# A change to a kernel

A Trainium2 kernel in raw Bass. Each change is traced through the code before it is run; then its result is given, and at the end why.

## The inputs

From the reference program:

~~~python
kernel_name = 'mk_macaron_d2_jaxref_r8_5f0de3'
~~~

The reference program's inputs, by name, type and shape:

~~~text
L0_attn_tokens: float32 [4, 512, 128]
L0_attn_norm_w: float32 [128]
L0_attn_Wq: float32 [128, 1024]
L0_attn_Wkv: float32 [128, 2048]
L0_attn_Wout: float32 [1024, 128]
L0_attn_Wg: float32 [128, 16]
L0_ffn_W1: float32 [512, 128]
L0_ffn_b1: float32 [512]
L0_ffn_W2: float32 [128, 512]
L0_ffn_b2: float32 [128]
L1_attn_ln_gamma: float32 [128]
L1_attn_ln_beta: float32 [128]
L1_attn_w_qkv: float32 [3072, 128]
L1_attn_w_out: float32 [128, 1024]
L1_attn_b_out: float32 [128]
L1_ffn_Wg: float32 [128, 8]
L1_ffn_bg: float32 [8]
L1_ffn_W1: float32 [8, 128, 512]
L1_ffn_W2: float32 [8, 512, 128]
L1_ffn_W3: float32 [8, 128, 512]
~~~

## The kernel

This version passes the check below. Parts that the changes do not touch are left out, as marked.

~~~python
import math
from contextlib import ExitStack
import concourse.bass as bass
from concourse import mybir
from concourse.bass import ds
F32 = mybir.dt.float32
F16 = mybir.dt.float16
BF16 = mybir.dt.bfloat16
I32 = mybir.dt.int32
U32 = mybir.dt.uint32
ALU = mybir.AluOpType
ACT = mybir.ActivationFunctionType
AX = mybir.AxisListType
PHASES = ("ffn", "attn0", "ffn", "moe", "attn1", "moe")
def macaron_block(nc: bass.Bass, ins, out, phases):
    tokens = ins["L0_attn_tokens"]
    NB, SEQ, D = tokens.shape
    P = 128
    TOK = NB * SEQ
    NT = TOK // P
    TPB = SEQ // P
    CH = 512
    NCH = TOK // CH
    TPC = CH // P
    INNER = ins["L0_attn_Wq"].shape[1]
    HEADS = ins["L0_attn_Wg"].shape[1]
    DH = INNER // HEADS
    PAIRS = HEADS // 2
    ITEMS = NB * PAIRS
    DFF = ins["L0_ffn_W1"].shape[0]
    FB = DFF // P
    EXPERTS, _, H = ins["L1_ffn_W1"].shape
    HB = H // P
    TOPK = 2
    ETILES = (TOPK * TOK + EXPERTS * (P - 1)) // P
    W_UP = 64.0
    LN_EPS = 1e-5
    RMS_EPS = 2.0 ** -23
    Q_UP = W_UP * DH ** -0.5
    EXP_LIFT = 4.0
    NEG = -1e30
    assert (P, CH, 2 * DH, TPC, TPB, HB) == (128, 512, 128, 4, 4, 4) and D == P
    ctx = ExitStack()
    with ctx:
        def sb(name, shape, dt):
            return ctx.enter_context(nc.sbuf_tensor(name, shape, dt))
        def sem(name):
            return ctx.enter_context(nc.semaphore(name))
        X = sb("X", [P, NT, D], F32)
        XN = sb("XN", [P, NT, D], F32)
        XTh = sb("XTh", [P, TOK], F16)
        XTl = sb("XTl", [P, TOK], F16)
        T32 = sb("T32", [P, CH], F32)
        ident = sb("ident", [P, P], F32)
        identh = sb("identh", [P, P], F16)
        identb = sb("identb", [P, P], BF16)
        mask_qk = sb("mask_qk", [P, CH], F32)
        mask_kq = sb("mask_kq", [P, P], BF16)
        ones32 = sb("ones32", [P, P], F32)
        onesh = sb("onesh", [P, P], F16)
        sel = sb("sel", [P, P], F16)
        before = sb("before", [P, P], F16)
        neghalf = sb("neghalf", [P, NT], F32)
        bst = sb("bst", [P, NT, 6], F32)
        mv = sb("mv", [P, NT, 2], F32)
        rstd = sb("rstd", [P, NT], F32)
        pw = sb("pw", [P, 4, NT], F32)
        b1c = sb("b1c", [P, FB], F32)
        b2h = sb("b2h", [P, D], F32)
        bout = sb("bout", [P, D], F32)
        normw = sb("normw", [P, 1], F32)
        gamma = sb("gamma", [P, 1], F32)
        beta = sb("beta", [P, 1], F32)
        bgate = sb("bgate", [P, EXPERTS], F32)
        F1 = sb("F1", [P, FB, P], F16)
        F2 = sb("F2", [P, FB, D], F16)
        fsm = sb("fsm", [P, 2, 4], F32)
        WQh = sb("WQh", [P, INNER], F16)
        WQl = sb("WQl", [P, INNER], F16)
# ... lines 80 to 101 left out
        ARENA = 19712
        GRING = 3
        arena = sb("arena", [P, ARENA], F32)
        used = [0]
        def carve(shape, dt):
            size = math.prod(shape)
            words = size if dt in (F32, I32, U32) else size // 2
            at = used[0]
            used[0] += words
            assert used[0] <= ARENA, used[0]
            v = arena[:, at:at + words]
            if dt != F32:
                v = v.bitcast(dt)
            names = "abcdef"[:len(shape)]
            if len(shape) > 1:
                v = v.rearrange(f"p ({' '.join(names)}) -> p {' '.join(names)}",
                                **{c: s for c, s in zip(names, shape)})
            return v
        h32 = carve([2, CH], F32)
        HH = carve([2, FB, CH], F16)
        HL = carve([2, FB, CH], F16)
        used[0] = 0
        RING = 4
        QKh = carve([RING, 2, CH], F16)
        QKl = carve([RING, 2, CH], F16)
        VH = carve([RING, TPB, 2, DH + 2], F16)
        VL = carve([RING, TPB, 2, DH], F16)
        PCOLS = 1280
        P32 = carve([2, PCOLS], F32)
        PH = carve([2, 2, PCOLS], F16)
        PL = carve([2, 2, PCOLS], F16)
        NM = carve([2, CH], F16)
        MX = carve([TPB, 2, DH], F16)
        O32 = carve([TPB, 2, DH], F32)
        OTh = carve([CH], F16)
        OTl = carve([CH], F16)
        osc = carve([2, 2, TPB], F32)
        masked = carve([2, CH], F32)
        MX_DONE = (0, 2, 6, 8)
        used[0] = 0
        XSs = carve([NT, TOPK, 2, D], F16)
        XSt = carve([ETILES, 2 * D], F16)
        Gy = XSs.rearrange("p a b c d -> p (a b c d)").bitcast(F32)
        used[0] = NT * TOPK * D + ETILES * D
        logits = carve([NT, EXPERTS], F32)
        top8 = carve([NT, 8], F32)
        idx8 = carve([NT, 8], U32)
        idxf = carve([TOPK, NT], F32)
        hot = carve([TOPK, NT, EXPERTS], F32)
        hoth = carve([NT, EXPERTS], F16)
        prod = carve([TOPK, NT, EXPERTS], F32)
        wts = carve([4, NT], F32)
        posf = carve([TOPK, NT], F32)
# ... lines 155 to 163 left out
        SA = carve([2, H], F32)
        G32 = carve([2, H], F32)
        GH = carve([GRING, HB, P], F16)
        GL = carve([GRING, HB, P], F16)
        YS = carve([2, D], F32)
        ps = ctx.enter_context(nc.psum_tensor("ps", [P, 8, CH], F32))
        x_sorted = nc.dram_tensor("x_sorted", (ETILES * P, 2 * D), F16).ap()
        y_sorted = nc.dram_tensor("y_sorted", (ETILES * P, D), F32).ap()
# ... lines 172 to 179 left out
        s_pool_step = sem("pool_step")
# ... lines 181 to 213 left out
        s_nm_ps = sem("nm_ps")
        s_nm_sb = sem("nm_sb")
        s_st_ps = sem("st_ps")
        s_ex_p = sem("ex_p")
# ... lines 218 to 246 left out
        def stored(m, parity):
            return m * ((ETILES + 1 - parity) // 2)
        def stepper(eng, chain):
            n = [0]
            def step(ins):
                n[0] += 1
                ins.then_inc(chain, 1)
                eng.wait_ge(chain, n[0])
            return step
# ... lines 256 to 284 left out
        NPIECE = len(pieces)
        def stage_as(i):
            src, cols = pieces[i][0], pieces[i][1]
            s = stage[:, i % 2, 0:cols]
            if len(src.shape) == 3:
                return s.rearrange("p (a b) -> p a b", a=src.shape[1])
            if len(src.shape) == 4:
                return s.rearrange("p (a b c) -> p a b c", a=src.shape[1], b=src.shape[2])
            return s
        LAGS = (0, 1, 2, 3, 4)
        def items(t):
            return tuple(t - lag if 0 <= t - lag < ITEMS else None for lag in LAGS)
        def seq_of(j):
            return j // PAIRS
        def run_items(body):
            for t in range(ITEMS + LAGS[-1]):
                body(t)
        MAX_UNITS = (((3, 0),), ((2, 0), (0, 3 * P)), ((1, 0),))
        EXP_UNITS = (((0, 0),), ((1, 0), (3, 3 * P)), ((2, 0),))
        UNIT_AT = (0, CH, 2 * CH)
        UNIT_W = (CH, CH, 2 * P)
        KEY_AT = {k: UNIT_AT[u] + at for u, unit in enumerate(EXP_UNITS) for k, at in unit}
        TLAGS = (0, 1, 3)
        def run_tiles(m, stages):
            for t in range(ETILES + TLAGS[-1]):
                for f, lag in zip(stages, TLAGS):
                    if f is not None and 0 <= t - lag < ETILES:
                        f(t - lag, ETILES * m + t - lag)
        def second_weights(i):
            bank = ps[:, 4 + i % 2, :]
            if i < 6:
                h_, l_, up = ((WQh, WQl, Q_UP), (WKh, WKl, W_UP), (WVh, WVl, W_UP))[i // 2]
                c = CH * (i % 2)
                return h_[:, c:c + CH], l_[:, c:c + CH], bank, up
            c = 4 * (i - 6)
            return WOh[:, c:c + 4], WOl[:, c:c + 4], bank.rearrange("p (c n) -> p c n", c=4), W_UP
# ... lines 321 to 349 left out
                    sp.wait_ge(s_xs_sent, 16 * TOPK * NT * (m + 1))
                    sp.wait_ge(s_zero_in, 16)
                    sp.dma_start(XSt, x_sorted.rearrange("(t p) d -> p t d", p=P)).then_inc(s_xs_in, 16)
                    base = ETILES * m
                    for t in range(ETILES):
                        sp.wait_ge(s_y_sb, base + t + 1)
                        sp.dma_start(y_sorted[t * P:(t + 1) * P, :], YS[:, t % 2, :]).then_inc(s_y_out[t % 2], 16)
            sp.wait_ge(s_x_done, len(plan))
            sp.dma_start(out.rearrange("b (t p) d -> p (b t) d", p=P), X[:]).then_inc(s_out_done, 16)
            sp.wait_ge(s_out_done, 16)
        @block.gpsimd
        def _(pool):
            g = nc.gpsimd
            step = stepper(pool, s_pool_step)
            g.memset(ones32[:], 1.0)
            g.memset(onesh[:], 1.0)
            step(g.memset(sel[:], 0.0))
            step(g.memset(sel[0:1], 1.0))
            step(g.memset(sel[DH:DH + 1], 1.0))
            g.memset(neghalf[:], -0.5)
            g.memset(mask_qk[:], 0.0)
            step(g.memset(mask_kq[:], 0.0))
            g.affine_select(out=ident[:], in_=ones32[:], pattern=[[-1, P]], compare_op=ALU.is_equal, fill=0.0,
                            base=0, channel_multiplier=1)
            g.affine_select(out=before[:], in_=onesh[:], pattern=[[1, P]], compare_op=ALU.is_gt, fill=0.0,
                            base=0, channel_multiplier=-1)
            g.affine_select(out=mask_qk[:, CH - P:CH], in_=mask_qk[:, CH - P:CH], pattern=[[-1, P]],
                            compare_op=ALU.is_ge, fill=NEG, base=0, channel_multiplier=1)
            step(g.affine_select(out=mask_kq[:], in_=mask_kq[:], pattern=[[1, P]], compare_op=ALU.is_ge, fill=NEG,
                                 base=0, channel_multiplier=-1))
            g.tensor_copy(identh[:], ident[:])
            g.iota(iota_e[:], pattern=[[0, NT], [1, EXPERTS]], base=0, channel_multiplier=0,
                   allow_small_or_imprecise_dtypes=True)
            g.iota(iota_t[:], pattern=[[1, ETILES], [0, EXPERTS]], base=0, channel_multiplier=0,
                   allow_small_or_imprecise_dtypes=True)
            step(g.memset(upto[:], 1.0))
            g.affine_select(out=upto[:], in_=upto[:], pattern=[[1, EXPERTS], [-1, EXPERTS]], compare_op=ALU.is_ge,
                            fill=0.0, base=0, channel_multiplier=0)
            step(g.tensor_copy(identb[:], ident[:]))
            pool.wait_ge(s_small_in, 16 * 7)
            step(g.tensor_scalar(b2h[:], b2h[:], 0.5, None, ALU.mult))
            g.tensor_scalar(small[:, 4:5], b2h[:, 0:1], 0.0, None, ALU.mult).then_inc(s_const_pool, 1)
            if "moe" in phases:
                zeros = XTh[:, 0:2 * D]
                step(g.memset(zeros, 0.0))
                g.dma_start(x_sorted.rearrange("(t p) d -> p t d", p=P),
                            zeros.unsqueeze(1).broadcast_to([P, ETILES, 2 * D])).then_inc(s_zero_in, 16)
                pool.wait_ge(s_zero_in, 16)
            def norm(n, twice_normed):
                pool.wait_ge(s_ln_mv, n + 1)
                var = mv[:, :, 1]
                step(g.tensor_scalar(pw[:, 0, :], var, LN_EPS, None, ALU.add))
                if twice_normed is None:
                    g.tensor_tensor(rstd[:], pw[:, 0, :], neghalf[:], ALU.pow).then_inc(s_ln_rstd, 1)
                    return
                step(g.tensor_tensor(pw[:, 1, :], pw[:, 0, :], neghalf[:], ALU.pow))
                step(g.tensor_tensor(pw[:, 2, :], pw[:, 1, :], pw[:, 1, :], ALU.mult))
                step(g.tensor_tensor(pw[:, 3, :], pw[:, 2, :], var, ALU.mult))
                step(g.tensor_scalar(pw[:, 3, :], pw[:, 3, :], twice_normed, None, ALU.add))
                step(g.tensor_tensor(pw[:, 2, :], pw[:, 3, :], neghalf[:], ALU.pow))
                g.tensor_tensor(rstd[:], pw[:, 1, :], pw[:, 2, :], ALU.mult).then_inc(s_ln_rstd, 1)
            based = [0]
            def add_to_x(row, n):
                pool.wait_ge(s_ln_xn, NCH * (n + 1))
                g.tensor_tensor(X[:], X[:], row.unsqueeze(1).broadcast_to([P, NT, D]), ALU.add
                                ).then_inc(s_x_based, 1)
                based[0] += 1
                pool.wait_ge(s_x_based, based[0])
            def ffn(n, f):
                add_to_x(b2h[:], n)
                for u in range(NCH * FB):
                    c = u // FB
                    pool.wait_ge(s_h_relu, NCH * FB * f + u + 1)
                    if c >= 2:
                        pool.wait_ge(s_dn_ps, NCH * f + c - 1)
                    g.tensor_copy(HH[:, c % 2, u % FB, :], h32[:, u % 2, :]).then_inc(s_h_hi, 1)
            def attention(n, a, second):
                if second:
                    add_to_x(bout[:], n)
                pool.wait_ge(s_ln_lo, NCH * (n + 1))
                base = a * ITEMS
                g.memset(MX, 0.0)
                g.memset(VH, 1.0).then_inc(s_att_set, 1)
                def body(t):
                    p, m, s, v, o = items(t)
                    if s is None:
                        return
                    j = base + s
                    b = s & 1
                    for u in range(3):
                        cols = slice(UNIT_AT[u], UNIT_AT[u] + UNIT_W[u])
                        if u == 0:
                            pool.wait_ge(s_ph_act, j + 1)
                        else:
                            pool.wait_ge(s_ex_p, 3 * j + u + 1)
                            g.tensor_copy(PH[:, b, :, cols], P32[:, :, cols]).then_inc(s_ph_pool, 1)
                            pool.wait_ge(s_ph_pool, 2 * j + u)
                        g.tensor_tensor(PL[:, b, :, cols], P32[:, :, cols], PH[:, b, :, cols], ALU.subtract
                                        ).then_inc(s_pl, 1)
                run_items(body)
            def moe(n, m):
                for j in range(TOPK):
                    for t in range(NT):
                        if j == 0 and t == 0:
                            pool.wait_ge(s_r_pos, m + 1)
                            pool.wait_ge(s_zero_in, 16)
# ... lines 456 to 476 left out
        def _(act):
            a_ = nc.scalar
            for i, (src, cols, view, hi, lo, up) in enumerate(pieces):
                act.wait_ge(s_w_in[i % 2], 16 * (i // 2 + 1))
                a_.activation(hi, view(stage[:, i % 2, 0:cols]), ACT.Copy, scale=up).then_inc(s_w_hi, 1)
            def norm(n, mode):
                for c in range(NCH):
                    act.wait_ge(s_ln_tp, NCH * n + c + 1)
                    o = XTh[:, c * CH:(c + 1) * CH]
                    if mode == "plain":
                        ins_ = a_.activation(o, ps[:, c % 2, :], ACT.Copy)
                    elif mode == "scaled":
                        ins_ = a_.activation(o, ps[:, c % 2, :], ACT.Copy, scale=normw[:])
                    else:
                        ins_ = a_.activation(o, ps[:, c % 2, :], ACT.Identity, scale=gamma[:], bias=beta[:])
                    ins_.then_inc(s_ln_hi, 1)
            def ffn(n, f):
                for u in range(NCH * FB):
                    act.wait_ge(s_up_ps, NCH * FB * f + u + 1)
                    if u >= 2:
                        act.wait_ge(s_h_lo, NCH * FB * f + u - 1)
                    a_.activation(h32[:, u % 2, :], ps[:, 2 + u % 2, :], ACT.Relu,
                                  bias=b1c[:, u % FB:u % FB + 1]).then_inc(s_h_relu, 1)
            def attention(n, a, second):
                base = a * ITEMS
                if second:
                    for i in range(8):
                        act.wait_ge(s_w_tp, i + 1)
                        hi, lo, src, up = second_weights(i)
                        a_.activation(hi, src, ACT.Copy, scale=up).then_inc(s_w_hi, 1)
                else:
                    act.wait_ge(s_g_ps, 1)
                    a_.activation(gates[:].rearrange("p a b -> p (a b)"), ps[:, 2, 0:NT * HEADS], ACT.Exp,
                                  scale=-1.0 / W_UP).then_inc(s_g_exp, 1)
                act.wait_ge(s_att_set, a + 1)
                def body(t):
                    p, m, s, v, o = items(t)
                    def exps(u):
                        j = base + s
                        act.wait_ge(s_st_ps, 3 * j + u + 1)
                        if s >= 1:
                            act.wait_ge(s_pl, 3 * j - 3 + u + 1)
                        a_.activation(P32[:, :, UNIT_AT[u]:UNIT_AT[u] + UNIT_W[u]], ps[:, 4:6, 0:UNIT_W[u]], ACT.Exp
                                      ).then_inc(s_ex_p, 1)
                    def p_high():
                        j = base + s
                        act.wait_ge(s_ex_p, 3 * j + 1)
                        if s >= 2:
                            act.wait_ge(s_av_ps, j - 1)
                        a_.activation(PH[:, s & 1, :, 0:CH], P32[:, :, 0:CH], ACT.Copy).then_inc(s_ph_act, 1)
                    def qk_high():
                        j = base + p
                        act.wait_ge(s_qk_ps, j + 1)
                        if p >= RING:
                            act.wait_ge(s_st_ps, 3 * (j - RING) + 3)
                        a_.activation(QKh[:, p % RING], ps[:, 0:2, :], ACT.Copy, scale=1.0 / W_UP).then_inc(s_qk_hi, 1)
                    def turned_high():
                        j = base + o
                        act.wait_ge(s_ot_ps, j + 1)
                        if o >= 1:
                            act.wait_ge(s_op_ps, j)
                        a_.activation(OTh, ps[:, 7, :], ACT.Copy).then_inc(s_oth_sb, 1)
                    def v_high():
                        j = base + p
                        act.wait_ge(s_v_ps, j + 1)
                        if p >= RING:
                            act.wait_ge(s_av_ps, j - RING + 1)
                        a_.activation(VH[:, p % RING, :, :, 0:DH],
                                      ps[:, 0, :].rearrange("p (a b c) -> p a b c", a=TPB, b=2), ACT.Copy,
                                      scale=1.0 / W_UP).then_inc(s_v_hi, 1)
                    def minus_max():
                        j = base + m
                        act.wait_ge(s_nm_ps, j + 1)
                        if m >= 2:
                            act.wait_ge(s_st_ps, 3 * (j - 2) + 3)
                        a_.activation(NM[:, m & 1], ps[:, 2, :], ACT.Copy, scale=-1.0, bias=EXP_LIFT
                                      ).then_inc(s_nm_sb, 1)
                    if s is not None:
                        exps(0)
                    if p is not None:
                        qk_high()
                    if o is not None:
                        turned_high()
                    if s is not None:
                        exps(1)
                        p_high()
                    if p is not None:
                        v_high()
                    if s is not None:
                        exps(2)
                    if m is not None:
                        minus_max()
                run_items(body)
            def moe(n, m):
                act.wait_ge(s_r_exp, 2 * m + 1)
                a_.activation(wts[:, 1, :], wts[:, 0, :], ACT.Exp).then_inc(s_r_exp, 1)
                def transposed(t, w):
                    act.wait_ge(s_t_ps, w + 1)
                    if t >= 2:
                        act.wait_ge(s_ab_ps, w - 1)
                    a_.activation(XTt[:, t % 2], ps[:, 0, 0:2 * P].rearrange("p (a b) -> p a b", a=2), ACT.Copy
                                  ).then_inc(s_t_sb, 1)
                def gate(t, w):
                    act.wait_ge(s_ab_ps, w + 1)
                    if t >= 2:
                        act.wait_ge(s_g32_rdy, w - 1)
                    a_.activation(SA[:, t % 2, :], ps[:, 1 + t % 2, :], ACT.Silu, scale=1.0 / W_UP).then_inc(s_a_sb, 1)
                run_tiles(m, (transposed, gate, None))
            for ph, n in plan:
# ... lines 586 to 593 left out
        def _(dve):
            v_ = nc.vector
            step = stepper(dve, s_dve_step)
            if "ffn" in phases:
# ... lines 598 to 602 left out
                for k in range(2):
                    step(v_.tensor_scalar(fsm[:, k, 1:2], ps[:, 0, k:k + 1], 1.0 / (DFF * D), 1e-5, ALU.mult, ALU.add))
                    step(v_.tensor_scalar(fsm[:, k, 2:3], fsm[:, k, 1:2], 0.5, None, ALU.mult))
                    step(v_.tensor_scalar(fsm[:, k, 3:4], fsm[:, k, 1:2], -0.5, None, ALU.mult))
                    w = XN[:, FB * k:FB * (k + 1), :]
                    low = XN[:, 2 * FB + FB * k:2 * FB + FB * (k + 1), :]
# ... lines 609 to 614 left out
            for i, (src, cols, view, hi, lo, up) in enumerate(pieces):
                dve.wait_ge(s_w_hi, i + 1)
                v_.scalar_tensor_tensor(lo, view(stage[:, i % 2, 0:cols]), up, hi, ALU.mult, ALU.subtract
                                        ).then_inc(s_w_lo, 1)
            def norm(n, mode):
# ... lines 620 to 630 left out
                for t in range(NT):
                    ins_ = v_.tensor_scalar(XN[:, t, :], X[:, t, :], mv[:, t, 0:1], rstd[:, t:t + 1],
                                            ALU.subtract, ALU.mult)
                    if t % TPC == TPC - 1:
                        ins_.then_inc(s_ln_xn, 1)
                for c in range(NCH):
                    dve.wait_ge(s_ln_hi, NCH * n + c + 1)
                    h = XTh[:, c * CH:(c + 1) * CH]
                    l = XTl[:, c * CH:(c + 1) * CH]
                    src = ps[:, c % 2, :]
                    if mode == "plain":
                        ins_ = v_.tensor_tensor(l, src, h, ALU.subtract)
                    elif mode == "scaled":
                        ins_ = v_.scalar_tensor_tensor(l, src, normw[:], h, ALU.mult, ALU.subtract)
                    else:
                        if c:
                            dve.wait_ge(s_ln_lo, NCH * n + c)
                        step(v_.tensor_scalar(T32[:], src, gamma[:], beta[:], ALU.mult, ALU.add))
                        ins_ = v_.tensor_tensor(l, T32[:], h, ALU.subtract)
                    ins_.then_inc(s_ln_lo, 1)
            def ffn(n, f, np_):
                def x_add(c):
                    dve.wait_ge(s_dn_ps, NCH * f + c + 1)
                    xs = X[:, TPC * c:TPC * (c + 1), :]
                    ins_ = v_.scalar_tensor_tensor(xs, ps[:, 4 + c % 2, :].rearrange("p (t d) -> p t d", t=TPC), 0.5,
                                                   xs, ALU.mult, ALU.add)
                    ins_.then_inc(s_x_att, 1)
# ... lines 658 to 666 left out
            def attention(n, a, second, xa, np_, fb):
                base = a * ITEMS
                if second:
                    dve.wait_ge(s_x_based, np_)
                    for i in range(8):
                        dve.wait_ge(s_w_hi, NPIECE + i + 1)
                        hi, lo, src, up = second_weights(i)
                        v_.scalar_tensor_tensor(lo, src, up, hi, ALU.mult, ALU.subtract).then_inc(s_w_lo, 1)
                else:
                    dve.wait_ge(s_g_exp, 1)
                    step(v_.tensor_scalar(gates[:], gates[:], 1.0, None, ALU.add))
                dve.wait_ge(s_att_set, a + 1)
                def body(t):
                    p, m, s, v, o = items(t)
                    def maxima(u):
# ... lines 682 to 686 left out
                        for i, at in MAX_UNITS[u]:
                            w = P * (i + 1)
                            for x in range(2):
                                n_ += 1
                                if n_ >= 3:
                                    dve.wait_ge(s_mx_red, n_ - 2)
                                v_.tensor_tensor_reduce(masked[:, x, 0:w], ps[:, 2 + x, at:at + w],
                                                        mask_qk[:, CH - w:CH], 1.0, NEG, ALU.add, ALU.max,
                                                        accum_out=MX[:, i, x, 0:1]).then_inc(s_mx_red, 1)
                    def qk_low():
                        j, r = base + p, p % RING
                        dve.wait_ge(s_qk_hi, j + 1)
                        v_.scalar_tensor_tensor(QKl[:, r], ps[:, 0:2, :], 1.0 / W_UP, QKh[:, r], ALU.mult, ALU.subtract
                                                ).then_inc(s_qk_lo, 1)
                    def turned_low():
                        dve.wait_ge(s_oth_sb, base + o + 1)
                        v_.tensor_tensor(OTl, ps[:, 7, :], OTh, ALU.subtract).then_inc(s_otl_sb, 1)
                    def v_low():
                        r = p % RING
                        dve.wait_ge(s_v_hi, base + p + 1)
                        v_.scalar_tensor_tensor(VL[:, r].rearrange("p a b c -> p (a b) c"),
                                                ps[:, 0, :].rearrange("p (a c) -> p a c", a=2 * TPB), 1.0 / W_UP,
                                                VH[:, r].rearrange("p a b c -> p (a b) c")[:, :, 0:DH],
                                                ALU.mult, ALU.subtract
                                                ).then_inc(s_v_lo, 1)
                    def evacuate():
# ... lines 713 to 716 left out
                        if not second:
                            q = seq_of(v) * TPB
                            h = (v % PAIRS) * 2
                            v_.tensor_tensor(osc[:, 0], den, gates[:, q:q + TPB, h:h + 2].rearrange("p a x -> p x a"),
                                             ALU.mult).then_inc(s_o_f, 1)
                            dve.wait_ge(s_o_f, fb + 2 * v + 1)
                            den = osc[:, 0]
# ... lines 724 to 730 left out
                    def add_out():
                        dve.wait_ge(s_op_ps, base + o + 1)
                        dve.wait_ge(s_x_att, xa + o)
                        q = seq_of(o) * TPB
                        xs = X[:, q:q + TPB, :]
                        v_.scalar_tensor_tensor(xs, ps[:, 1, :].rearrange("p (t d) -> p t d", t=TPB), 1.0 / W_UP, xs,
                                                ALU.mult, ALU.add).then_inc(s_x_att, 1)
                    if m is not None:
                        maxima(0)
# ... lines 740 to 753 left out
            def moe(n, m):
# ... lines 755 to 822 left out
                def result(t, w):
                    k = t % 2
                    dve.wait_ge(s_y_ps, w + 1)
                    if t >= 2:
                        dve.wait_ge(s_y_out[k], (t // 2) * 16 + 16 * stored(m, k))
                    v_.tensor_scalar(YS[:, k, :], ps[:, 5 + k, 0:D], 0.5 / W_UP, None, ALU.mult).then_inc(s_y_sb, 1)
                run_tiles(m, (None, product, result))
                dve.wait_ge(s_xs_sent, 16 * TOPK * NT * (m + 1))
# ... lines 831 to 856 left out
        def _(pe):
            mm = nc.tensor.matmul
            pe.wait_ge(s_const_pool, 1)
            if "ffn" in phases:
# ... lines 861 to 864 left out
                for k in range(2):
                    pe.wait_ge(s_f_tern, k + 1)
                    for c in range(FB):
                        ins_ = nc.tensor.transpose(ps[:, 1 + k, c * P:(c + 1) * P], XN[:, FB * k + c, :], ident[:])
                    ins_.then_inc(s_f_tp, 1)
                pe.wait_ge(s_f_got, 2)
            def norm(n):
                for c in range(NCH):
                    pe.wait_ge(s_ln_xn, NCH * n + c + 1)
                    if c >= 2:
                        pe.wait_ge(s_ln_lo, NCH * n + c - 1)
                    for i in range(TPC):
                        ins_ = nc.tensor.transpose(ps[:, c % 2, i * P:(i + 1) * P], XN[:, TPC * c + i, :], ident[:])
                    ins_.then_inc(s_ln_tp, 1)
            def split_mm(dst, sh, sl, mh, ml, inc=None):
                mm(dst, sh, mh, start=True, stop=False)
                mm(dst, sh, ml, start=False, stop=False)
                ins_ = mm(dst, sl, mh, start=False, stop=True)
                if inc is not None:
                    ins_.then_inc(inc, 1)
                return ins_
            def ffn(n, f):
                def down(c):
                    pe.wait_ge(s_h_lo, NCH * FB * f + FB * (c + 1))
                    for i in range(TPC):
                        for k in range(FB):
                            for part in (HH, HL):
                                ins_ = mm(ps[:, 4 + c % 2, i * D:(i + 1) * D], part[:, c % 2, k, i * P:(i + 1) * P],
                                          F2[:, k, :], start=(k == 0 and part is HH), stop=(k == FB - 1 and part is HL))
                    ins_.then_inc(s_dn_ps, 1)
                for c in range(NCH):
                    pe.wait_ge(s_ln_lo, NCH * n + c + 1)
                    for k in range(FB):
                        u = FB * c + k
                        if u >= 2:
                            pe.wait_ge(s_h_relu, NCH * FB * f + u - 1)
                        mm(ps[:, 2 + u % 2, :], F1[:, k, :], XTh[:, c * CH:(c + 1) * CH], start=True, stop=False)
                        mm(ps[:, 2 + u % 2, :], F1[:, k, :], XTl[:, c * CH:(c + 1) * CH], start=False, stop=True
                           ).then_inc(s_up_ps, 1)
                    if c >= 1:
                        down(c - 1)
                down(NCH - 1)
            def attention(n, a, second, xa):
                base = a * ITEMS
                pe.wait_ge(s_ln_lo, NCH * (n + 1))
                if second:
                    for i in range(8):
# ... lines 912 to 918 left out
                        for b in range(4):
# ... lines 920 to 924 left out
                            else:
                                src = stage[:, 0, (c - 24) * P:(c - 23) * P]
                            ins_ = nc.tensor.transpose(ps[:, 4 + i % 2, b * P:(b + 1) * P], src, ident[:])
                        ins_.then_inc(s_w_tp, 1)
                    pe.wait_ge(s_w_lo, NPIECE + 8)
                else:
                    pe.wait_ge(s_w_lo, NPIECE)
                    for t in range(NT):
                        tok = slice(t * P, (t + 1) * P)
                        split_mm(ps[:, 2, t * HEADS:(t + 1) * HEADS], XTh[:, tok], XTl[:, tok], WGh[:], WGl[:],
                                 s_g_ps if t == NT - 1 else None)
                    pe.wait_ge(s_g_exp, 1)
                pe.wait_ge(s_att_set, a + 1)
                def body(t):
                    p, m, s, v, o = items(t)
                    def project_qk():
                        j = base + p
                        if p >= 1:
                            pe.wait_ge(s_v_lo, j)
                        if p >= LAGS[-1] + 1:
                            pe.wait_ge(s_x_att, xa + p - LAGS[-1])
                        hp = slice((p % PAIRS) * P, (p % PAIRS + 1) * P)
                        seq = slice(seq_of(p) * SEQ, (seq_of(p) + 1) * SEQ)
                        split_mm(ps[:, 0, :], WQh[:, hp], WQl[:, hp], XTh[:, seq], XTl[:, seq])
                        split_mm(ps[:, 1, :], WKh[:, hp], WKl[:, hp], XTh[:, seq], XTl[:, seq], s_qk_ps)
                    def project_v():
                        pe.wait_ge(s_qk_lo, base + p + 1)
                        hp = slice((p % PAIRS) * P, (p % PAIRS + 1) * P)
                        for i in range(TPB):
                            k = seq_of(p) * SEQ + i * P
                            tok = slice(k, k + P)
                            split_mm(ps[:, 0, i * P:(i + 1) * P], XTh[:, tok], XTl[:, tok], WVh[:, hp], WVl[:, hp],
                                     s_v_ps if i == TPB - 1 else None)
                    def maxima(u):
                        j, r = base + m, m % RING
                        if u == 0:
                            pe.wait_ge(s_qk_hi, j + 1)
                            if m >= 1:
                                pe.wait_ge(s_nm_sb, j)
                        else:
                            pe.wait_ge(s_mx_red, 8 * j + MX_DONE[u])
                        for n_, (i, at) in enumerate(MAX_UNITS[u]):
                            for x in range(2):
                                rows = slice(x * DH, (x + 1) * DH)
                                ins_ = mm(ps[:, 2 + x, at:at + (i + 1) * P], QKh[rows, r, 0, i * P:(i + 1) * P],
                                          QKh[rows, r, 1, 0:(i + 1) * P], start=(n_ == 0),
                                          stop=(n_ == len(MAX_UNITS[u]) - 1))
                        ins_.then_inc(s_mx_ps, 1)
                    def max_rows():
                        pe.wait_ge(s_mx_red, 8 * (base + m) + 8)
                        for i in range(TPB):
                            ins_ = mm(ps[:, 2, i * P:(i + 1) * P], MX[:, i].rearrange("p x d -> p (x d)"), identh[:],
                                      start=True, stop=True)
                        ins_.then_inc(s_nm_ps, 1)
                    def scores(u):
                        j, r = base + s, s % RING
                        if u == 0:
                            pe.wait_ge(s_nm_sb, j + 1)
                            pe.wait_ge(s_qk_lo, j + 1)
                        if u or s >= 1:
                            pe.wait_ge(s_ex_p, 3 * j + u)
                        for n_, (k, at) in enumerate(EXP_UNITS[u]):
                            w = SEQ - k * P
                            blk = slice(k * P, (k + 1) * P)
                            for part in range(4):
                                for x in range(2):
                                    rows = slice(x * DH, (x + 1) * DH)
                                    if part == 3:
                                        keys, queries = sel[rows], NM[rows, s & 1, k * P:SEQ]
                                    else:
                                        keys = (QKl if part == 1 else QKh)[rows, r, 1, blk]
                                        queries = (QKl if part == 2 else QKh)[rows, r, 0, k * P:SEQ]
                                    mm(ps[:, 4 + x, at:at + w], keys, queries, start=(n_ == 0 and part == 0),
                                       stop=False)
                    def score_masks(u):
                        for n_, (k, at) in enumerate(EXP_UNITS[u]):
                            for x in range(2):
                                ins_ = mm(ps[:, 4 + x, at:at + P], identb[:], mask_kq[:], start=False,
                                          stop=(n_ == len(EXP_UNITS[u]) - 1))
                        ins_.then_inc(s_st_ps, 1)
                    def outputs(x):
                        j, r, b = base + v, v % RING, v & 1
                        if x == 0:
                            pe.wait_ge(s_pl, 3 * j + 3)
                            if v >= 1:
                                pe.wait_ge(s_o_ev, j)
                        elif v >= 1:
                            pe.wait_ge(s_otl_sb, j)
                        for i in range(TPB):
                            c = i * (DH + 1)
                            for k in range(i + 1):
                                at = KEY_AT[k] + (i - k) * P
                                ph_, pl_ = PH[:, b, x, at:at + P], PL[:, b, x, at:at + P]
                                mm(ps[:, 6 + x, c:c + DH + 1], ph_, VH[:, r, k, x, 0:DH + 1], start=(k == 0), stop=False)
                                mm(ps[:, 6 + x, c:c + DH], ph_, VL[:, r, k, x, :], start=False, stop=False)
                                ins_ = mm(ps[:, 6 + x, c:c + DH + 1], pl_, VH[:, r, k, x, 0:DH + 1], start=False,
                                          stop=(k == i))
                        if x == 1:
                            ins_.then_inc(s_av_ps, 1)
                    def turn_outputs():
                        pe.wait_ge(s_o_ev, base + o + 1)
                        for i in range(TPB):
                            ins_ = nc.tensor.transpose(ps[:, 7, i * P:(i + 1) * P],
                                                       O32[:, i].rearrange("p x d -> p (x d)"), ident[:])
                        ins_.then_inc(s_ot_ps, 1)
                    def project_out():
                        pe.wait_ge(s_otl_sb, base + o + 1)
                        if p is not None:
                            pe.wait_ge(s_qk_lo, base + p + 1)
                        elif o >= 1:
                            pe.wait_ge(s_x_att, xa + o)
                        for i in range(TPB):
                            blk = slice(i * P, (i + 1) * P)
                            split_mm(ps[:, 1, i * D:(i + 1) * D], OTh[:, blk], OTl[:, blk],
                                     WOh[:, o % PAIRS], WOl[:, o % PAIRS], s_op_ps if i == TPB - 1 else None)
                    if s is not None:
                        scores(0)
# ... lines 1042 to 1072 left out
            def moe(n, m):
                pe.wait_ge(s_ln_lo, NCH * (n + 1))
                pe.wait_ge(s_w_lo, NPIECE)
                for t in range(NT):
                    tok = slice(t * P, (t + 1) * P)
                    split_mm(ps[:, 2, t * EXPERTS:(t + 1) * EXPERTS], XTh[:, tok], XTl[:, tok], RGh[:], RGl[:],
                             s_r_ps if t == NT - 1 else None)
                pe.wait_ge(s_r_hot, 2 * m + 1)
                mm(ps[:, 3, 0:NT * EXPERTS], before[:], hoth.rearrange("p t e -> p (t e)"), start=True, stop=False)
                for t in range(NT - 1):
                    mm(ps[:, 3, (t + 1) * EXPERTS:NT * EXPERTS].rearrange("p (t e) -> p t e", e=EXPERTS), onesh[:],
                       hoth[:, t, :].unsqueeze(1).broadcast_to([P, NT - 1 - t, EXPERTS]), start=False,
                       stop=(t == NT - 2))
                for t in range(NT):
                    ins_ = mm(ps[:, 4, 0:EXPERTS], onesh[:], hoth[:, t, :], start=(t == 0), stop=(t == NT - 1))
                ins_.then_inc(s_r_rank, 1)
                pe.wait_ge(s_r_hot, 2 * m + 2)
                pe.wait_ge(s_xs_in, 16 * (m + 1))
                offsets = []
                def load_offsets(t):
                    _, at = nc.values_load_multi_w_load_instructions(
                        tile_ei[0:1, t:min(t + 8, ETILES)], engines=(mybir.EngineType.PE,), min_val=0,
                        max_val=(EXPERTS - 1) * H,
                        skip_runtime_bounds_check_because="VectorE clamps the expert to the last one before it scales")
                    offsets.extend(at)
                load_offsets(0)
                def turned(t, w):
                    if t >= 1:
                        pe.wait_ge(s_t_sb, w)
                    for part in range(2):
                        ins_ = mm(ps[:, 0, part * P:(part + 1) * P], XSt[:, t, part * D:(part + 1) * D], identh[:],
                                  start=True, stop=True)
                    ins_.then_inc(s_t_ps, 1)
# ... lines 1106 to 1143 left out
def kernel(**inputs):
# ... lines 1145 to 1150 left out
    for name, a in inputs.items():
        a = _np.ascontiguousarray(a)
        arrays[f"in_{name}"] = a
        args[name] = nc.dram_tensor(f"in_{name}", a.shape, _mybir.dt.from_np(a.dtype), kind="ExternalInput").ap()
    shape = inputs["L0_attn_tokens"].shape
    out = nc.dram_tensor("out_x", shape, _mybir.dt.float32, kind="ExternalOutput").ap()
# ... lines 1157 to 1159 left out
~~~

## The check

Each version is built for the chip and then run in the instruction-level simulator with its race detector on. The run must end, and the outputs must be finite and agree with the reference within bounds. A version can fail by a data race, a semaphore race, a deadlock, NaN or inf, wrong values, a read of memory that it has not written, or a refusal by the build. The simulator fills memory that was never written with NaN and refuses most reads of bytes that still belong to an earlier tile.

## Change 1, to the kernel above

~~~diff
--- before.py
+++ after.py
@@ -39,6 +39,7 @@
     Q_UP = W_UP * DH ** -0.5
     EXP_LIFT = 4.0
     NEG = -1e30
+    MASK_UP = 60000.0
     assert (P, CH, 2 * DH, TPC, TPB, HB) == (128, 512, 128, 4, 4, 4) and D == P
     ctx = ExitStack()
     with ctx:
@@ -55,7 +56,8 @@
         identh = sb("identh", [P, P], F16)
         identb = sb("identb", [P, P], BF16)
         mask_qk = sb("mask_qk", [P, CH], F32)
-        mask_kq = sb("mask_kq", [P, P], BF16)
+        mask_rows = sb("mask_rows", [P, 2, P], F16)
+        mask_keys = sb("mask_keys", [P, 2, P], F16)
         ones32 = sb("ones32", [P, P], F32)
         onesh = sb("onesh", [P, P], F16)
         sel = sb("sel", [P, P], F16)
@@ -130,7 +132,7 @@
         P32 = carve([2, PCOLS], F32)
         PH = carve([2, 2, PCOLS], F16)
         PL = carve([2, 2, PCOLS], F16)
-        NM = carve([2, CH], F16)
+        NM = carve([2, 2, CH], F16)
         MX = carve([TPB, 2, DH], F16)
         O32 = carve([TPB, 2, DH], F32)
         OTh = carve([CH], F16)
@@ -368,16 +370,25 @@
             step(g.memset(sel[DH:DH + 1], 1.0))
             g.memset(neghalf[:], -0.5)
             g.memset(mask_qk[:], 0.0)
-            step(g.memset(mask_kq[:], 0.0))
+            step(g.memset(mask_rows[:], 0.0))
             g.affine_select(out=ident[:], in_=ones32[:], pattern=[[-1, P]], compare_op=ALU.is_equal, fill=0.0,
                             base=0, channel_multiplier=1)
             g.affine_select(out=before[:], in_=onesh[:], pattern=[[1, P]], compare_op=ALU.is_gt, fill=0.0,
                             base=0, channel_multiplier=-1)
             g.affine_select(out=mask_qk[:, CH - P:CH], in_=mask_qk[:, CH - P:CH], pattern=[[-1, P]],
                             compare_op=ALU.is_ge, fill=NEG, base=0, channel_multiplier=1)
-            step(g.affine_select(out=mask_kq[:], in_=mask_kq[:], pattern=[[1, P]], compare_op=ALU.is_ge, fill=NEG,
-                                 base=0, channel_multiplier=-1))
-            g.tensor_copy(identh[:], ident[:])
+            step(g.tensor_copy(identh[:], ident[:]))
+            g.affine_select(out=mask_rows[:, 0, :], in_=mask_rows[:, 0, :], pattern=[[1, P]], compare_op=ALU.is_ge,
+                            fill=-MASK_UP, base=0, channel_multiplier=-1)
+            step(g.affine_select(out=mask_rows[0:DH, 1, :], in_=mask_rows[0:DH, 1, :], pattern=[[1, P]],
+                                 compare_op=ALU.is_ge, fill=-MASK_UP, base=-1, channel_multiplier=-1))
+            step(g.tensor_copy(mask_rows[DH:P, 1, :], mask_rows[DH:P, 0, :]))
+            g.tensor_scalar(mask_keys[:, 0, :], identh[:], MASK_UP, None, ALU.mult)
+            step(g.tensor_scalar(mask_keys[DH:P, 1, :], identh[DH:P, :], MASK_UP, None, ALU.mult))
+            step(g.tensor_scalar(mask_keys[0:DH, 1, 0:1], identh[0:DH, 0:1], 0.0, None, ALU.mult))
+            step(g.tensor_scalar(mask_keys[0:DH, 1, 1:P], identh[0:DH, 0:P - 1], MASK_UP, None, ALU.mult))
+            step(g.memset(mask_keys[0:1, 0, :], 1.0))
+            step(g.memset(mask_keys[DH:DH + 1, 1, :], 1.0))
             g.iota(iota_e[:], pattern=[[0, NT], [1, EXPERTS]], base=0, channel_multiplier=0,
                    allow_small_or_imprecise_dtypes=True)
             g.iota(iota_t[:], pattern=[[1, ETILES], [0, EXPERTS]], base=0, channel_multiplier=0,
@@ -429,6 +440,9 @@
                 pool.wait_ge(s_ln_lo, NCH * (n + 1))
                 base = a * ITEMS
                 g.memset(MX, 0.0)
+                for i in range(TPB):
+                    for b in range(2):
+                        g.tensor_copy(NM[:, :, b, i * P:(i + 1) * P], mask_rows[:])
                 g.memset(VH, 1.0).then_inc(s_att_set, 1)
                 def body(t):
                     p, m, s, v, o = items(t)
@@ -549,8 +563,10 @@
                         act.wait_ge(s_nm_ps, j + 1)
                         if m >= 2:
                             act.wait_ge(s_st_ps, 3 * (j - 2) + 3)
-                        a_.activation(NM[:, m & 1], ps[:, 2, :], ACT.Copy, scale=-1.0, bias=EXP_LIFT
-                                      ).then_inc(s_nm_sb, 1)
+                        for x in range(2):
+                            row = slice(x * DH, x * DH + 1)
+                            a_.activation(NM[row, x, m & 1], ps[row, 2, :], ACT.Copy, scale=-1.0, bias=EXP_LIFT
+                                          ).then_inc(s_nm_sb, 1)
                     if s is not None:
                         exps(0)
                     if p is not None:
@@ -960,7 +976,7 @@
                         if u == 0:
                             pe.wait_ge(s_qk_hi, j + 1)
                             if m >= 1:
-                                pe.wait_ge(s_nm_sb, j)
+                                pe.wait_ge(s_nm_sb, 2 * j)
                         else:
                             pe.wait_ge(s_mx_red, 8 * j + MX_DONE[u])
                         for n_, (i, at) in enumerate(MAX_UNITS[u]):
@@ -979,7 +995,7 @@
                     def scores(u):
                         j, r = base + s, s % RING
                         if u == 0:
-                            pe.wait_ge(s_nm_sb, j + 1)
+                            pe.wait_ge(s_nm_sb, 2 * (j + 1))
                             pe.wait_ge(s_qk_lo, j + 1)
                         if u or s >= 1:
                             pe.wait_ge(s_ex_p, 3 * j + u)
@@ -987,19 +1003,24 @@
                             w = SEQ - k * P
                             blk = slice(k * P, (k + 1) * P)
                             for part in range(4):
+                                if part == 3 and w == P:
+                                    continue
                                 for x in range(2):
                                     rows = slice(x * DH, (x + 1) * DH)
+                                    first = at
                                     if part == 3:
-                                        keys, queries = sel[rows], NM[rows, s & 1, k * P:SEQ]
+                                        keys, queries = sel[rows], NM[rows, x, s & 1, (k + 1) * P:SEQ]
+                                        first = at + P
                                     else:
                                         keys = (QKl if part == 1 else QKh)[rows, r, 1, blk]
                                         queries = (QKl if part == 2 else QKh)[rows, r, 0, k * P:SEQ]
-                                    mm(ps[:, 4 + x, at:at + w], keys, queries, start=(n_ == 0 and part == 0),
+                                    mm(ps[:, 4 + x, first:at + w], keys, queries, start=(n_ == 0 and part == 0),
                                        stop=False)
                     def score_masks(u):
                         for n_, (k, at) in enumerate(EXP_UNITS[u]):
                             for x in range(2):
-                                ins_ = mm(ps[:, 4 + x, at:at + P], identb[:], mask_kq[:], start=False,
+                                ins_ = mm(ps[:, 4 + x, at:at + P], mask_keys[:, x, :],
+                                          NM[:, x, (base + s) & 1, k * P:(k + 1) * P], start=False,
                                           stop=(n_ == len(EXP_UNITS[u]) - 1))
                         ins_.then_inc(s_st_ps, 1)
                     def outputs(x):
~~~

### Trace

1. The hunks in order.
 - `MASK_UP = 60000.0` is added.
 - `mask_kq` (BF16) is replaced by `mask_rows` and `mask_keys`, each [P, 2, P] F16.
 - `NM` grows from [2, CH] to [2, 2, CH] F16 inside the arena.
 - Pool constants: the stepped memset and stepped `affine_select` of `mask_kq` go. The `identh` copy becomes a step, and a build of both masks follows.
 - Pool `attention`: eight copies fill `NM` from `mask_rows` before `s_att_set`.
 - ACT `minus_max`: two one-row activations, each adding 1 to `s_nm_sb`.
 - PE `maxima`: the wait becomes `2 * j`.
 - PE `scores`: the wait becomes `2 * (j + 1)`, and part 3 skips the diagonal block.
 - PE `score_masks`: operands become `mask_keys[:, x, :]` and an `NM` slice, into banks 4 and 5.

2. Fp16 range. 60000 = 1875 * 32, exact in fp16 and below 65504. The product is -3.6e9 in fp32, so the exponential gives 0. There is no overflow.

3. `mask_kq` in SBUF took 256 B a partition and the new pair takes 1024 B, a growth of 768 B. The arena size is unchanged. Attention words: 2048 + 2048 + 1056 + 1024 + 2560 + 2560 + 2560 + 1024 (`NM`) + 256 + 512 + 256 + 256 + 16 + 1024 = 17200, under 19712. The SBUF total cannot be formed, since lines 80 to 101 are left out.

4. Pool constants, in issue order after the change:
 - `step(g.memset(mask_rows[:], 0.0))`: increment, then wait.
 - `g.affine_select(out=ident[:], in_=ones32[:], ...)`: no increment.
 - `affine_select` of `before`: no increment.
 - `affine_select` of `mask_qk`: no increment.
 - `step(g.tensor_copy(identh[:], ident[:]))`.
 `step` is `ins.then_inc(chain, 1)` followed by `eng.wait_ge(chain, n[0])`, so its wait stands behind its own instruction. Which wait lies between the write of `ident` and its read by the copy? The last wait before the copy belongs to the `mask_rows` memset, issued before `ident` is written. In the version before, `step(g.affine_select(out=mask_kq[:], ...))` stood between the two, and its wait covered `ident`. That wait went with the removed line.

5. Does being on one queue order that pair? The Trainium skill, "GPSIMD Engine Reference", says that consecutive Pool instructions are no barrier: completion gates only what waits on the semaphore, and stale bytes arise when the reader touches partitions that another core wrote. Here both instructions work partition by partition, so on the chip each core would meet its own data in order. The race detector is the question.
 The kernel pays for an own-semaphore wait on exactly this form: `g.tensor_copy(PH...).then_inc(s_ph_pool, 1)` then `pool.wait_ge(s_ph_pool, 2 * j + u)` before the subtraction on the same partitions, in a hot loop. `add_to_x` waits on `s_x_based` likewise. VectorE waits `s_mx_red, n_ - 2` before it reuses `masked[:, x]`, although one other instruction lies between. A completion wait is thus treated as needed even with an instruction between. The `ident` to `identh` pair has none on any schedule. This suspicion stays open as a read-after-write race.

6. The rest of the constants. `mask_rows[:, 0]` and `mask_rows[0:DH, 1]` are written after the memset and `identh` steps. The second write is stepped, so the copy of `mask_rows[DH:P, 0]` is covered. `mask_keys` reads `identh` after its step. `mask_keys[:, 0, :]` is covered by three later steps before row 0 gets 1.0. Row 64 of side 1 is written after its stepped multiply. The later `identb` copy reads `ident` behind many waits. Starts at partitions 0 and 64 match those of the old `sel` memsets.

7. Mask algebra.
 - Side 0: key `k` from 1 to 127 uses row `k` with `MASK_UP`, and `mask_rows[k, 0, q]` is filled where `q < k`. Row 0 is all ones and carries minus the maximum. Key 0 needs no mask.
 - Side 1: rows 0 to 63 hold `identh[p, k - 1]`, so row `p` serves key `p + 1`. `base=-1` fills where `q < p + 1`. This covers keys 1 to 64. Rows 65 to 127 serve their own keys, and row 64 carries the maximum.
 - Each masked key gets one term and each unmasked key 0. The values are right.

8. `NM` rows and part 3. `max_rows` leaves side `x` in partition `64 * x` of bank 2, because only column 0 of each `MX` half is nonzero. `minus_max` writes just those rows. In part 3 `sel[rows]` is zero elsewhere and `NM` holds finite 0 or -60000, so the extra products are 0. For k = 0 part 3 covers columns 128 to 511 and the mask matmul covers 0 to 127. For k = 3, `w == P` skips part 3, and the mask matmul supplies the maximum. `start` still comes only with `n_ == 0 and part == 0`, and the last mask matmul still stops.

9. Parity. `second_weights` gives INNER = 1024, so HEADS = 16, PAIRS = 8 and ITEMS = 8 * NB, which is even. `(base + s) & 1` therefore equals `s & 1` and `m & 1`.

10. `s_nm_sb` counts. j = 0: ACT brings it to 2, and `scores` waits for 2. j = 1: `maxima` waits for 2, `scores` for 4. Middle j = 9: `maxima` waits for 18, which needs both rows of item 8. Last item: `2 * (j + 1)` equals all increments. One engine issues them, so nothing else printed can meet the wait. `NM` reuse waits for `s_st_ps` at `3 * (j - 2) + 3`, and the last reader now is `score_masks`, which increments it after its reads.

11. The `NM` prefill sits ahead of `g.memset(VH, 1.0).then_inc(s_att_set, 1)`. ACT and PE both wait for `a + 1`. Pool waits for `s_ln_lo` first, as it did before overwriting `MX` in the shared arena. Earlier arena users feed X and its normalisation; parts of `moe` are left out and are not judged.

12. Weighing. Space, values, counts, parity and operand rules hold on the printed lines. One ordering is lost: the `identh` copy reads `ident` with no wait after its write, and it comes at the start of the kernel. A detector that asks for a completion wait within an engine, as the waits in step 5 suggest, should report it first. The remaining doubt is whether it counts same-partition Pool instructions as ordered. The forecast is a data race on `ident`.

Verdict before the run: it fails with a data race (chance of passing: 27 in 100).

### Result

The version failed with a data race.

~~~text
RaceCondition: Single-core race (core 0)
READ(ident) without proper synchronization with prior op WRITE(ident) which is Pool instruction #14, but this READ is only synchronized with Pool instructions through #12.
Prior Instruction I-268 :  PL TensorScalarAffineSelect wait:S[pool_step]>=4 out=[dt.float32@ident_set:[[128, 128], [1, 128]]] in=[R[Pool_zero], dt.float32@ones32_set:[[128, 128], [1, 128]]] base=0 pattern=[[-1, 128]] channel_multiplier=1 compare_op=AluOpType.is_equal fill_value=nan 
Current Instruction I-273 :  PL TensorCopy out=[dt.float16@identh_set:[[128, 128], [1, 128]]] in=[dt.float32@ident_set:[[128, 128], [1, 128]]]  update:S[pool_step]++1
~~~

## Trying a fix

Steps 4 and 5 found it: I-273, the `identh` copy, reads `ident` from I-268, Pool #14, while `pool_step` >= 4 reaches only #12. A completion wait is owed before the copy; stepping the last preceding `affine_select` restores the removed line's cover. No other changed constant lacks one.

~~~diff
--- before.py
+++ after.py
@@ -376,6 +376,6 @@
             g.affine_select(out=before[:], in_=onesh[:], pattern=[[1, P]], compare_op=ALU.is_gt, fill=0.0,
                             base=0, channel_multiplier=-1)
-            g.affine_select(out=mask_qk[:, CH - P:CH], in_=mask_qk[:, CH - P:CH], pattern=[[-1, P]],
-                            compare_op=ALU.is_ge, fill=NEG, base=0, channel_multiplier=1)
+            step(g.affine_select(out=mask_qk[:, CH - P:CH], in_=mask_qk[:, CH - P:CH], pattern=[[-1, P]],
+                                 compare_op=ALU.is_ge, fill=NEG, base=0, channel_multiplier=1))
             step(g.tensor_copy(identh[:], ident[:]))
             g.affine_select(out=mask_rows[:, 0, :], in_=mask_rows[:, 0, :], pattern=[[1, P]], compare_op=ALU.is_ge,
~~~

The `mask_qk` selection becomes the fifth step, so its wait stands after the write of `ident` and before the copy, as the removed `mask_kq` step did. The counter in `stepper` renumbers later steps by itself, and no memory is added. The remaining risk is a second fault behind the first: the `NM` prefill against earlier arena users in left-out lines. The printed orderings and mask values hold, so a pass is likely. Chance of passing: 86 in 100.

The patched version failed with a data race.

~~~text
RaceCondition: Serialization hazard (Pool instruction with Q7 core 4 reading SBUF partitions 64-79 then Pool instruction with Q7 core 0 reading SBUF partitions 64-79): the earlier instruction is Pool instruction #21 and engine Pool is only synchronized with Pool instructions through #20 when the current instruction issues; two Q7 cores both reading, or both writing, the same 16 SBUF partitions at the same time can corrupt data and hang the Pool engine (seen on trn2 hardware). Make the Pool engine wait for the earlier instruction's completion before it issues the current one.
Earlier instruction:
[cut]
~~~

### A second try, on top of the first

The first fault is gone: `ident` is no longer reported, and a second fault that it hid now shows; the message is cut after "Earlier instruction:". Counting on from `ident` as #14, the `mask_rows[DH:P, 1, :]` copy is #20 and the unstepped multiply into `mask_keys[:, 0, :]` is #21. That multiply starts at partition 0, so Q7 core 4 reads `identh` on partitions 64-79. The next multiply, into `mask_keys[DH:P, 1, :]`, starts at partition 64, so cores counted from there give 64-79 to core 0. Its issue follows only the wait for #20. Change 1 added both lines. A repair has to supply a completion wait between them, so the first multiply becomes a step. The other printed changes of start partition already have one.

~~~diff
--- before.py
+++ after.py
@@ -384,5 +384,5 @@
                                  compare_op=ALU.is_ge, fill=-MASK_UP, base=-1, channel_multiplier=-1))
             step(g.tensor_copy(mask_rows[DH:P, 1, :], mask_rows[DH:P, 0, :]))
-            g.tensor_scalar(mask_keys[:, 0, :], identh[:], MASK_UP, None, ALU.mult)
+            step(g.tensor_scalar(mask_keys[:, 0, :], identh[:], MASK_UP, None, ALU.mult))
             step(g.tensor_scalar(mask_keys[DH:P, 1, :], identh[DH:P, :], MASK_UP, None, ALU.mult))
             step(g.tensor_scalar(mask_keys[0:DH, 1, 0:1], identh[0:DH, 0:1], 0.0, None, ALU.mult))
~~~

The wait for #21 now precedes the multiply that starts at partition 64. That multiply, the partition-0 pieces and both one-row memsets are each steps, so no later start change in the constants overlaps unfinished work. The `NM` prefill copies all start at partition 0. `stepper` counts the extra increment itself. What remains is a hidden fault in attention, such as an arena overlap in left-out lines; the printed waits make that unlikely. Chance of passing: 87 in 100.

The patched version passed the check.

The run confirms both orderings in the simulator; the patched version was not run on a chip. The first added step was run without the second; the second was not run without the first. The patch cures the faults with two added waits and keeps the whole change. In the first try, "No other changed constant lacks one" is false: the first `mask_keys` multiply lacked a wait. So its "The printed orderings and mask values hold" is false for the orderings. `identb` is still built, though no printed line reads it now.

## Why change 1 failed

Two rules decide it, both from the messages. The check asks for a completion wait before a Pool read of bytes that an earlier Pool instruction wrote. Two Q7 cores must not both read, or both write, the same 16 SBUF partitions at once, and the cores are counted from the operand's start partition. So a change of start partition that puts another core on partitions which both instructions read, or both write, needs a wait even where no data passes between the two.

Before the change, `step(g.affine_select(out=mask_kq[:], ...))` stood between the write of `ident` and the copy, and its wait covered that write. The `mask_keys` multiplies did not exist then.

For `ident`, only the checker likely objects: both operands start at partition 0 and span 128 partitions, so each Q7 core reads what it wrote itself. "GPSIMD Engine Reference" § 2.1 puts the stale read where a different core wrote the bytes. The second hazard is real on trn2: two reads of `identh` with different starts put two cores on the same partitions. The chip was not run.

The trace in hindsight. Steps 4 and 5 decided the first failure: the lost wait, and the suspicion kept open. The message settles that the checker does not take same-partition Pool instructions as ordered. The 17200 arena words, the 768 B growth and the `s_nm_sb` counts 2, 4 and 18 recount correctly.

The second fault was missed. Step 6 checked data dependences and legal starts, and its three later steps cover `mask_keys[:, 0, :]` only before the one-row memset, not before the very next multiply, which starts at partition 64. Step 12's "One ordering is lost" therefore falls short: a second wait was needed.

The patched version keeps the mask algebra, `NM` layout and semaphore counts, so the closings of steps 7 to 10 hold in the simulator. Steps 3 and 11 touched left-out lines, and said so.

To carry over. When a Pool constant is removed together with its `step`, list every un-stepped write that its wait also covered, and check that a wait still stands between each of those writes and the next instruction that reads or overwrites its bytes. Where new Pool instructions change their start partition, check also for a wait after every earlier Pool instruction where both read, or both write, the same partitions through different cores, even if no data passes between the two.
